# A change to a kernel

A Trainium2 kernel in Tile for eight cores. Each change is traced through the code before it is run; then its result is given, and at the end why.

## The inputs

From the reference program:

~~~python
kernel_name = 'mk_conv_seq_d2_conv_nchw384_ce5685'
~~~

The reference program's inputs, by name, type and shape, before any split over the cores:

~~~text
x: bfloat16 [4, 384, 48, 48]
L0_conv_conv_w: bfloat16 [384, 1, 7, 7]
L0_conv_bn_gamma: bfloat16 [384]
L0_conv_bn_beta: bfloat16 [384]
L0_conv_bn_mean: bfloat16 [384]
L0_conv_bn_var: bfloat16 [384]
L0_conv_ln_gamma: bfloat16 [384]
L0_conv_ln_beta: bfloat16 [384]
L0_conv_qkv_w: bfloat16 [1152, 384]
L0_conv_qkv_b: bfloat16 [1152]
L0_conv_proj_w: bfloat16 [384, 384]
L0_conv_proj_b: bfloat16 [384]
L1_conv_dw_w: bfloat16 [384, 1, 7, 7]
L1_conv_dw_b: bfloat16 [384]
L1_conv_ln_g: bfloat16 [384]
L1_conv_ln_b: bfloat16 [384]
L1_conv_w1: bfloat16 [384, 1536]
L1_conv_b1: bfloat16 [1536]
L1_conv_grn_g: bfloat16 [1536]
L1_conv_grn_b: bfloat16 [1536]
L1_conv_w2: bfloat16 [1536, 384]
L1_conv_b2: bfloat16 [384]
~~~

## The kernel

This version passes the check below.

~~~python
import ml_dtypes
import numpy as np
import concourse.bass as bass
import concourse.tile as tile
from concourse import mybir
from concourse.libnrt import PhysicalAddress, get_dma_mask_from_physical, logical_to_physical_core_id
from concourse.kernels.custom_comms.mesh import tile_mesh_allgather_device
F32 = mybir.dt.float32
BF = mybir.dt.bfloat16
I32 = mybir.dt.int32
AF = mybir.ActivationFunctionType
ALU = mybir.AluOpType
AX = mybir.AxisListType
ET = mybir.EngineType
GROUPS = [list(range(8))]
C, NT, NQ, HD, CH = 384, 2304, 1152, 48, 384
SCALE = HD ** -0.5
SAFE = 60.0
def input_shard_spec():
    return {"x": (("core_a", "core_b"), None, None, None)}
def _bf(a):
    return np.ascontiguousarray(np.asarray(a, dtype=np.float32).astype(ml_dtypes.bfloat16))
def _tables():
    ident = np.eye(128, dtype=np.float32)
    perm = np.zeros((128, 3, 512), np.float32)
    for c in range(C):
        h, d = divmod(c, HD)
        perm[c % 128, c // 128, h * 64 + d] = 1.0
    sel = np.zeros((128, 128), np.float32)
    sel[48, 0:64] = 1.0
    sel[112, 64:128] = 1.0
    m32 = np.zeros((128, 32), np.float32)
    for p in range(128):
        m32[p, p % 32] = 1.0
    blk = np.zeros((128, 32), np.float32)
    blk[0:48, 0::2] = 1.0
    blk[64:112, 1::2] = 1.0
    misc = np.concatenate([ident, sel, m32, blk], axis=1)
    edge = np.zeros((2, 128, 8), np.float32)
    for h in range(2):
        for p in range(128):
            s = p // 32
            for r in range(3):
                edge[h, p, r] = float(h) if r < 3 - s else 1.0
            for r in range(8, 12):
                edge[h, p, r - 5] = float(1 - h) if r >= 11 - s else 1.0
            edge[h, p, 7] = 1.0 if p in (48, 112) else 0.0
    pair = np.zeros((8, 128, 8), np.float32)
    for k in range(8):
        pair[k, :, k] = 1.0
        pair[k, :, k ^ 1] = 1.0
    return misc, perm, edge, pair
def kernel(tc, ins, outs):
    nc = tc.nc
    x = ins["x"]
    out = outs[0]
    misc_n, perm_n, edge_n, pair_n = _tables()
    misc_d = nc.inline_tensor(_bf(misc_n), name="misc_c")
    perm_d = nc.inline_tensor(_bf(perm_n), name="perm_c")
    edge_d = nc.inline_tensor(edge_n, name="edge_c")
    pair_d = nc.inline_tensor(pair_n, name="pair_c")
    zero_d = nc.inline_tensor(_bf(np.zeros((128, 3, 1536))), name="zero_c")
    yland = [nc.dram_tensor(f"yland{i}", [8, 128, CH], BF) for i in range(9)]
    x1d = nc.dram_tensor("x1d", [C, 32, 48], BF)
    pid = nc.partition_id()
    h = pid % 2
    partner = nc.s_assert_within(pid + 1 - 2 * h, 0, 7)
    def crow(j):
        return lin((2 - j) * 8, (2 * j - 2) * 8)
    def lin(a, b):
        return a + h * b if b > 0 else (a if b == 0 else (a + b) + (1 - h) * (-b))
    def gtok(j, dr):
        return lin((16 - 8 * j + dr) * 48, (8 + 16 * j) * 48)
    def ltok(j, dr):
        return lin((16 - 8 * j + dr) * 48, (16 * j - 16) * 48)
    with (
        tc.sbuf_pool(name="sb", bufs=1) as sb,
        tc.sbuf_pool(name="wk", bufs=2) as wk,
    ):
        cur = {}
        pro = tc.psum_pool(name="pp", bufs=7)
        cur["pool"], cur["bufs"] = pro.__enter__(), 7
        def psS():
            return cur["pool"].tile([128, 2, 512], F32, name="psS", bufs=2)
        def psO():
            return cur["pool"].tile([128, 2, 512], F32, name="psO", bufs=1)
        def psM(dt=F32, shape=(128, 512)):
            return cur["pool"].tile(list(shape), dt, name="psM", bufs=cur["bufs"])
        nc.scalar.preload_act_table_set("natural_log_exp_and_others")
        x_sb = sb.tile([128, 3, NQ], BF, name="x_sb")
        x_ot = sb.tile([128, 3, NQ], BF, name="x_ot", tag="x1")
        xr = x[0].rearrange("(t p) h w -> p t (h w)", p=128)
        xg = x[0].rearrange("(g c) h w -> c g (h w)", c=32)
        misc = sb.tile([128, 320], BF, name="misc")
        ident, sel, m32, blk = misc[:, 0:128], misc[:, 128:256], misc[:, 256:288], misc[:, 288:320]
        edge = sb.tile([128, 8], F32, name="edge")
        pairm = sb.tile([128, 8], F32, name="pairm")
        wqkp = sb.tile([128, 3, 3, 512], BF, name="wqkp", tag="tW")
        wqT, wkT, perm = wqkp[:, 0], wqkp[:, 1], wqkp[:, 2]
        qkvw = sb.tile([96, 12, C], BF, name="qkvw", tag="tB")
        pw = sb.tile([128, 3, C], BF, name="pw", tag="pw")
        EARLY = [("L0_conv_ln_gamma", 3), ("L0_conv_ln_beta", 3), ("L0_conv_bn_gamma", 3), ("L0_conv_bn_beta", 3),
                 ("L0_conv_bn_mean", 3), ("L0_conv_bn_var", 3), ("L0_conv_proj_b", 3)]
        LATE = [("L1_conv_dw_b", 3), ("L1_conv_ln_g", 3), ("L1_conv_ln_b", 3), ("L1_conv_b2", 3), ("L1_conv_b1", 12),
                ("L1_conv_grn_g", 12), ("L1_conv_grn_b", 12)]
        PCOL = {}
        n0 = 8
        for nm, k in EARLY:
            PCOL[nm] = n0
            n0 += k
        n1 = 0
        for nm, k in LATE:
            PCOL[nm] = 36 + n1
            n1 += k
        prow0 = sb.tile([n0, 128], BF, name="prow0")
        prow1 = sb.tile([n1, 128], BF, name="prow1")
        prm = sb.tile([128, 36 + n1], F32, name="prm")
        grnb = sb.tile([128, 12], BF, name="grnb")
        vbp = sb.tile([128, 4], BF, name="vbp")
        pb = sb.tile([128, 3], F32, name="pb")
        def load_row(eng, nm, k, t, r0):
            eng.dma_start(out=t[r0 : r0 + k, :], in_=ins[nm].rearrange("(t p) -> t p", p=128))
        nc.vector.memset(prow0[0:8, :], 0.0)
        v_sb = sb.tile([128, 18, 8, 64], BF, name="v_sb", tag="tV")
        pwT = sb.tile([128, 4, C], BF, name="pwT")
        ones = sb.tile([128, 128], BF, name="ones")
        nc.scalar.dma_start(out=misc[:], in_=misc_d[:, :])
        for j in range(3):
            nc.sync.dma_start(out=x_sb[:, :, j * CH : (j + 1) * CH], in_=xr[:, :, bass.ds(gtok(j, 0), CH)])
        def load_taps(w, name, eng):
            t = sb.tile([128, 12, 56], BF, name="taps", tag="taps")
            nc.vector.memset(t[:], 0.0)
            wf = w.rearrange("(g c) o kh kw -> c g (o kh kw)", c=32)
            for s in range(4):
                eng.dma_start(out=t[32 * s : 32 * s + 32, :, 0 : 49 - 7 * s], in_=wf[:, :, 7 * s : 49])
            return t
        taps0 = load_taps(ins["L0_conv_conv_w"], "taps0", nc.scalar)
        nc.scalar.dma_start(out=qkvw[:], in_=ins["L0_conv_qkv_w"].rearrange("(j o) c -> o j c", o=96))
        xsl = []
        def xs_tile():
            t = sb.tile([128, 12, 12, 48], BF, name="xs", tag="xs", bufs=2)
            return t
        def load_xs0(j, engs):
            t = xs_tile()
            for s in range(4):
                if not isinstance(engs, (list, tuple)):
                    engs = [engs] * 4
                eng = engs[s]
                dst = t[32 * s : 32 * s + 32].rearrange("c g h w -> c g (h w)")
                if j < 2:
                    eng.dma_start(out=dst, in_=xg[:, :, bass.ds(gtok(j, s - 3), 576)])
                else:
                    if s < 3:
                        eng.dma_start(out=dst[:, :, 0 : (3 - s) * 48], in_=xg[:, :, bass.ds(h * ((37 + s) * 48), (3 - s) * 48)])
                    eng.dma_start(out=dst[:, :, (3 - s) * 48 : (11 - s) * 48], in_=xg[:, :, bass.ds(h * (40 * 48), 384)])
                    eng.dma_start(out=dst[:, :, (11 - s) * 48 :], in_=xg[:, :, bass.ds(8 * 48 + h * (36 * 48), (s + 1) * 48)])
            return t
        nc.vector.memset(ones[:], 1.0)
        nc.vector.memset(wqkp[:, 0:2], 0.0)
        nc.vector.memset(v_sb[:], 0.0)
        nc.vector.memset(v_sb[:, :, :, 48:49], 1.0)
        nc.vector.memset(pwT[:], 0.0)
        xs00 = load_xs0(0, [nc.sync, nc.scalar, nc.sync, nc.scalar])
        nc.gpsimd.dma_start(out=x_ot[:], in_=xr[:, :, bass.ds((1 - h) * NQ, NQ)])
        nc.gpsimd.dma_start(out=perm, in_=perm_d[:, :, :])
        r0 = 8
        for nm, k in EARLY:
            load_row(nc.sync, nm, k, prow0, r0)
            r0 += k
        qb = ins["L0_conv_qkv_b"]
        for i in range(2):
            nc.sync.dma_start(
                out=prow0[4 * i : 4 * i + 4, :].rearrange("r (s z) -> r s z", s=2)[:, :, 0:48],
                in_=qb[768 * i : 768 * i + 384].rearrange("(r s d) -> r s d", s=2, d=48))
        nc.sync.dma_start(out=edge[:], in_=edge_d[bass.ds(h, 1), :, :].rearrange("a p f -> p (a f)"))
        xs01 = load_xs0(1, nc.sync)
        nc.sync.dma_start(out=pw[:], in_=ins["L0_conv_proj_w"].rearrange("(j o) c -> o j c", o=128))
        nc.sync.dma_start(out=pairm[:], in_=pair_d[bass.ds(pid, 1), :, :].rearrange("a p f -> p (a f)"))
        r0 = 0
        for nm, k in LATE:
            load_row(nc.sync, nm, k, prow1, r0)
            r0 += k
        taps1 = load_taps(ins["L1_conv_dw_w"], "taps1", nc.sync)
        x1v = x1d[:, :, :].rearrange("(t p) h w -> p t (h w)", p=128)
        x1g = x1d[:, :, :].rearrange("(g c) h w -> c g (h w)", c=32)
        nc.sync.dma_start(out=x1v, in_=zero_d[:, :, :])
        eps6 = sb.tile([128, 2], F32, name="eps6")
        nc.vector.memset(eps6[:, 0:1], 1e-6)
        nc.vector.memset(eps6[:, 1:2], 1e-5)
        def P(nm, j):
            return prm[:, PCOL[nm] + j : PCOL[nm] + j + 1]
        def diag_part(wd, taps, k, eng):
            src = taps[:].rearrange("p g (a k) -> p (g a) k", a=2)[:, :, 0:7]
            eng.tensor_tensor(
                wd[:, 6 * k : 6 * k + 6],
                src[:, 6 * k : 6 * k + 6].unsqueeze(3).to_broadcast([128, 6, 7, 32]),
                m32.unsqueeze(1).unsqueeze(1).to_broadcast([128, 6, 7, 32]),
                ALU.mult,
            )
        wd0 = sb.tile([128, 24, 7, 32], BF, name="wd0", tag="wd0")
        for k in range(4):
            diag_part(wd0, taps0, k, nc.vector)
        bn = sb.tile([128, 9], F32, name="bn")
        def params0():
            pt0 = psM(BF, (128, 128))
            nc.tensor.transpose(pt0[:, 0:n0], prow0[:], ident[0:n0, 0:n0])
            nc.vector.tensor_copy(prm[:, 0:n0], pt0[:, 0:n0])
            nc.vector.tensor_copy(vbp[:], prm[:, 4:8])
            c_g, c_b, c_m, c_v = (PCOL["L0_conv_bn_" + n] for n in ("gamma", "beta", "mean", "var"))
            nc.scalar.activation(bn[:, 6:9], prm[:, c_v : c_v + 3], AF.Ln, bias=eps6[:, 1:2])
            nc.scalar.activation(bn[:, 6:9], bn[:, 6:9], AF.Exp, scale=-0.5)
            nc.vector.tensor_mul(bn[:, 0:3], bn[:, 6:9], prm[:, c_g : c_g + 3])
            nc.vector.tensor_mul(bn[:, 6:9], bn[:, 0:3], prm[:, c_m : c_m + 3])
            nc.vector.tensor_sub(bn[:, 3:6], prm[:, c_b : c_b + 3], bn[:, 6:9])
        wvT = sb.tile([128, 3, C], BF, name="wvT")
        def wtrans():
            for t in range(3):
                for i, dst in enumerate((wkT, wqT, wvT)):
                    b0 = {0: 4, 1: 0, 2: 8}[i]
                    pt = psM(BF, (128, 4, 96))
                    for j in range(4):
                        nc.tensor.transpose(pt[:, j, :], qkvw[:, b0 + j, 128 * t : 128 * t + 128], ident[0:96, 0:96])
                    if i < 2:
                        o = dst[:, t, :].rearrange("p (h z) -> p h z", z=64)[:, :, 0:48]
                        nc.scalar.copy(o, pt[:].rearrange("p j (s d) -> p (j s) d", s=2))
                    else:
                        nc.scalar.copy(dst[:, t, :], pt[:].rearrange("p j o -> p (j o)"))
        def run(*micro):
            for m in micro:
                for _, f in m:
                    f()
        class LN:
            def __init__(self, src, dst, gname, bname, main):
                self.src, self.dst, self.g, self.b, self.main = src, dst, gname, bname, main
                self.n = CH
            def s1(self):
                def mm(t):
                    if t == 0:
                        self.mu_ps = psM()
                        if callable(self.src):
                            self.src = self.src()
                    nc.tensor.matmul(self.mu_ps[:, 0:CH], ones[:], self.src[:, t, :], start=(t == 0), stop=(t == 2))
                    if t == 2:
                        mu = wk.tile([128, CH], BF, name="mu")
                        if self.main:
                            nc.vector.tensor_scalar(mu[:], self.mu_ps[:, 0:CH], 1.0 / C, None, ALU.mult)
                        else:
                            nc.scalar.activation(mu[:], self.mu_ps[:, 0:CH], AF.Copy, scale=1.0 / C)
                        self.xc = wk.tile([128, 3, CH], BF, name="xc", bufs=3)
                        nc.vector.tensor_tensor(self.xc[:], self.src, mu[:].unsqueeze(1).to_broadcast([128, 3, CH]), ALU.subtract)
                        self.sq = wk.tile([128, 3, CH], BF, name="sq", bufs=2)
                        if self.main:
                            nc.vector.tensor_tensor(self.sq[:], self.xc[:], self.xc[:], ALU.mult)
                        else:
                            nc.scalar.activation(self.sq[:], self.xc[:], AF.Square)
                return [(200, lambda t=t: mm(t)) for t in range(3)]
            def s2(self):
                def mm(t):
                    if t == 0:
                        self.v_ps = psM()
                    nc.tensor.matmul(self.v_ps[:, 0:CH], ones[:], self.sq[:, t, :], start=(t == 0), stop=(t == 2))
                return [(200, lambda t=t: mm(t)) for t in range(3)]
            def s3(self):
                def f():
                    xc, dst = self.xc, self.dst
                    lnv = wk.tile([128, CH], F32, name="lnv", bufs=1)
                    nc.scalar.activation(lnv[:], self.v_ps[:, 0:CH], AF.Ln, bias=eps6[:, 0:1], scale=1.0 / C)
                    rstd = wk.tile([128, CH], BF, name="rstd")
                    nc.scalar.activation(rstd[:], lnv[:], AF.Exp, scale=-0.5)
                    nc.vector.tensor_tensor(xc[:], xc[:], rstd[:].unsqueeze(1).to_broadcast([128, 3, CH]), ALU.mult)
                    eng = nc.vector if self.main else nc.gpsimd
                    for t in range(3):
                        eng.tensor_scalar(dst[:, t, :], xc[:, t, :], P(self.g, t), P(self.b, t), ALU.mult, ALU.add)
                return [(0, f)]
        WAIT = [(0, None)]
        def mark(k):
            return [(0, k)]
        def after(k, n):
            return [(0, (k, n))]
        def ln_fill(l):
            return l.s1() + mark("a") + after("a", 9) + l.s2() + mark("b") + after("b", 4) + l.s3()
        ORDER = [(0, 3), (1, 3)] + [(a, d) for a in range(2) for d in (2, 4, 1, 5, 0, 6)]
        def conv_part(acc, xin, wd, t, idx):
            av = acc[:, 0:CH].rearrange("p (r w) -> p r w", w=48)
            for i in idx:
                a, d = ORDER[i]
                off = d - 3
                j0, j1 = max(0, -off), 48 - max(0, off)
                for g4 in range(4):
                    g = 4 * t + g4
                    nc.tensor.matmul(
                        av[32 * g4 : 32 * g4 + 32, :, j0:j1],
                        wd[:, 2 * g + a, d, :],
                        xin[:, g, 4 * a : 4 * a + 8, j0 + off : j1 + off],
                        start=(i == 0),
                        stop=(i == len(ORDER) - 1),
                        tile_position=(0, 32 * g4),
                        skip_group_check=True,
                    )
        WARM = 18
        xn = sb.tile([128, 3, NT], BF, name="xn", tag="tA")
        zn = sb.tile([128, 3, NQ], BF, name="zn", tag="tZ")
        q_sb = sb.tile([128, 4, NQ], BF, name="q_sb", tag="tQ")
        k_sb = sb.tile([128, 4, NT], BF, name="k_sb", tag="tK")
        attn = sb.tile([128, 4, NQ], BF, name="attn")
        def sl(c):
            return slice(c * CH, (c + 1) * CH)
        def conv(xin, wd, t, evac):
            box = {}
            def f(i):
                if i == 0:
                    box["acc"] = psM()
                conv_part(box["acc"], xin(), wd, t, (i,))
                if i == 13:
                    evac(box["acc"][:, 0:CH])
            return [(200, lambda i=i: f(i)) for i in range(14)]
        def conv0(xin, zc, t):
            return conv(xin, wd0, t, lambda acc: nc.vector.tensor_scalar(
                zc()[:, t, :], acc, bn[:, t : t + 1], bn[:, 3 + t : 4 + t], ALU.mult, ALU.add))
        def accum(mms, evac):
            box = {}
            def f(i):
                if i == 0:
                    box["acc"] = psM()
                a, b = mms[i]
                nc.tensor.matmul(box["acc"][:, 0:CH], a, b, start=(i == 0), stop=(i == len(mms) - 1))
                if i == len(mms) - 1:
                    evac(box["acc"][:, 0:CH])
            return [(200, lambda i=i: f(i)) for i in range(len(mms))]
        def kproj(r, c, act=False):
            def evac(acc):
                if act:
                    nc.scalar.activation(k_sb[:, r, sl(c)], acc, AF.Identity, bias=edge[:, 7:8])
                else:
                    nc.vector.tensor_scalar(k_sb[:, r, sl(c)], acc, edge[:, 7:8], None, ALU.add)
            return accum([(wkT[:, t, 128 * r : 128 * r + 128], xn[:, t, sl(c)]) for t in range(3)], evac)
        def qproj(r, q):
            ts = [t for t in range(3) if 96 * r < 128 * t + 128 and 96 * r + 96 > 128 * t]
            return accum(
                [(wqT[:, t, 128 * r : 128 * r + 128], xn[:, t, sl(q)]) for t in range(3)]
                + [(perm[:, t, 128 * r : 128 * r + 128], zn[:, t, sl(q)]) for t in ts],
                lambda acc: nc.vector.tensor_scalar(q_sb[:, r, sl(q)], acc, prm[:, r : r + 1], None, ALU.add))
        def vproj(kt):
            return accum(
                [(xn[:, t, 128 * kt : 128 * kt + 128], wvT[:, t, :]) for t in range(3)],
                lambda acc: nc.vector.tensor_copy(v_sb[:, kt, :, 0:48], acc.rearrange("p (h d) -> p h d", d=48)))
        lns = []
        for c in range(6):
            src = x_sb if c < 3 else x_ot
            lns.append(LN(src[:, :, sl(c % 3)], xn[:, :, sl(c)], "L0_conv_ln_gamma", "L0_conv_ln_beta", False))
        NV = 4
        zc0 = wk.tile([128, 3, CH], BF, name="zc")
        lz = LN(zc0[:], zn[:, :, sl(0)], "L0_conv_ln_gamma", "L0_conv_ln_beta", False)
        cv = [conv0(lambda: xs00, lambda: zc0, t) for t in range(3)]
        L = lns
        def kp(c):
            return kproj(0, c, act=True)
        def vp(*ks):
            for k in ks:
                run(vproj(k))
        with tc.manual_schedule(engines={ET.PE}):
            warm = psM()
            for i in range(WARM):
                nc.tensor.matmul(warm[:, 0:512], ones[:], wqkp[:, 0, 0, :], start=True, stop=True)
            wtrans()
            run(L[0].s1(), L[1].s1(), L[0].s2(), L[2].s1())
            params0()
            run(L[0].s3(), L[1].s2(), L[1].s3(), L[2].s2(), L[2].s3(), kp(0), kp(1), cv[0], kp(2), L[3].s1(), cv[1], L[3].s2(), L[3].s3())
            run(L[4].s1(), cv[2], L[4].s2(), L[4].s3(), L[5].s1(), lz.s1(), kp(3), L[5].s2(), kp(4), lz.s2(), lz.s3(), L[5].s3())
            vp(*range(NV))
            run(kp(5), qproj(0, 0))
        w1 = sb.tile([128, 3, 1536], BF, name="w1", tag="tB")
        nc.sync.dma_start(out=w1[:], in_=ins["L1_conv_w1"].rearrange("(t p) f -> p t f", p=128))
        pt1 = psM(BF, (128, 128))
        nc.tensor.transpose(pt1[:, 0:n1], prow1[:], ident[0:n1, 0:n1])
        nc.vector.tensor_copy(prm[:, 36 : 36 + n1], pt1[:, 0:n1])
        nc.vector.tensor_copy(grnb[:], prm[:, PCOL["L1_conv_grn_b"] : PCOL["L1_conv_grn_b"] + 12])
        wd1 = sb.tile([128, 24, 7, 32], BF, name="wd1")
        def pw_tr(r):
            box = {}
            def f(j):
                if j == 0:
                    box["pt"] = psM(BF, (128, 3, 128))
                pt = box["pt"]
                for s in range(2):
                    c0 = 96 * r + 48 * s
                    nc.tensor.transpose(pt[64 * s : 64 * s + 48, j, :], pw[:, j, c0 : c0 + 48], ident)
                if j == 2:
                    for s in range(2):
                        nc.vector.tensor_copy(pwT[64 * s : 64 * s + 48, r, :], pt[64 * s : 64 * s + 48].rearrange("p j o -> p (j o)"))
            return [(200, lambda j=j: f(j)) for j in range(3)]
        def pbias():
            def f():
                acc = psM()
                for t in range(3):
                    for r in range(4):
                        nc.tensor.matmul(acc[:, t : t + 1], pwT[:, r, 128 * t : 128 * t + 128], vbp[:, r : r + 1], start=(r == 0), stop=(r == 3))
                c0 = PCOL["L0_conv_proj_b"]
                nc.vector.tensor_tensor(pb[:], acc[:, 0:3], prm[:, c0 : c0 + 3], ALU.add)
            return [(600, f)]
        x1 = sb.tile([128, 3, NQ], BF, name="x1", tag="x1")
        def proj(q, t):
            return accum(
                [(pwT[:, r, 128 * t : 128 * t + 128], attn[:, r, sl(q)]) for r in range(4)],
                lambda acc: nc.vector.scalar_tensor_tensor(
                    x1[:, t, sl(q)], acc, pb[:, t : t + 1], x_sb[:, t, sl(q)], ALU.add, ALU.add))
        pro.__exit__(None, None, None)
        main = tc.psum_pool(name="ps", bufs=1, reuse_waits="tile")
        cur["pool"], cur["bufs"] = main.__enter__(), 2
        LAG = 2
        NOW = 10 ** 6
        def attention(units, fillers, rate):
            steps = [(q, r, kt) for (q, r) in units for kt in range(18)]
            nst = len(steps)
            flat = [(min(dl, nst - 4), c, f) for dl, m in fillers for c, f in m]
            for k in range(len(flat) - 2, -1, -1):
                flat[k] = (min(flat[k][0], flat[k + 1][0]),) + flat[k][1:]
            cum = [0.0]
            for _, c, _f in flat:
                cum.append(cum[-1] + c)
            marks = {}
            def needed(i):
                best = 0.0
                for k in range(fi, len(flat)):
                    if k + 1 == len(flat) or flat[k + 1][0] != flat[k][0]:
                        best = max(best, (cum[k + 1] - cum[fi]) / max(1, flat[k][0] - i))
                return best
            pend, late = {}, []
            budget, fi, n, av, last, i = 0.0, 0, len(steps), 0, -9, 0
            O = None
            while True:
                if i < n:
                    q, r, kt = steps[i]
                    S = psS()
                    for par in range(2):
                        b = 64 * par
                        for c in range(2):
                            k0 = 128 * kt + 64 * c
                            nc.tensor.matmul(
                                S[64 * c : 64 * c + 64, par, 0:CH],
                                k_sb[b : b + 64, r, k0 : k0 + 64],
                                q_sb[b : b + 64, r, sl(q)],
                                start=True, stop=True, tile_position=(b, 64 * c),
                            )
                    pt = wk.tile([128, 2, CH], BF, name="pt", bufs=6)
                    nc.scalar.activation(pt[:], S[:, :, 0:CH], AF.Exp, scale=SCALE)
                    pend[i] = pt
                done = 0
                while av < n and av <= i - LAG and done < 2:
                    q, r, kt = steps[av]
                    if kt == 0 and i < last + 3:
                        break
                    if kt == 0:
                        O = psO()
                    pt = pend.pop(av)
                    for half in range(2):
                        for par in range(2):
                            nc.tensor.matmul(
                                O[64 * par : 64 * par + 64, half, 0:CH],
                                v_sb[64 * half : 64 * half + 64, kt, 2 * r + par, :],
                                pt[64 * half : 64 * half + 64, par, :],
                                start=(kt == 0), stop=(kt == 17), tile_position=(64 * half, 64 * par),
                            )
                    if kt == 17:
                        last = i
                        o0 = wk.tile([128, CH], F32, name="o0", bufs=1)
                        nc.vector.tensor_copy(o0[:], O[:, 0, 0:CH])
                        ou = wk.tile([128, CH], BF, name="ou")
                        nc.vector.tensor_tensor(ou[:], o0[:], O[:, 1, 0:CH], ALU.add)
                        def norm(q=q, r=r, ou=ou):
                            bc = psM()
                            nc.tensor.matmul(bc[:, 0:CH], sel, ou[:], start=True, stop=True)
                            rec = wk.tile([128, CH], F32, name="rec", bufs=1)
                            nc.vector.reciprocal(rec[:], bc[:, 0:CH])
                            nc.vector.tensor_tensor(attn[:, r, sl(q)], ou[:], rec[:], ALU.mult)
                        late.append((i + 3, norm))
                    av += 1
                    done += 1
                while late and late[0][0] <= i:
                    late.pop(0)[1]()
                budget += max(rate, needed(i))
                if i % 2 == 1 or i >= n or (fi < len(flat) and flat[fi][0] <= i):
                    while fi < len(flat):
                        dl, c, f = flat[fi]
                        if isinstance(f, tuple):
                            if i < marks.get(f[0], -99) + f[1] and i < n and dl > i:
                                break
                        else:
                            if budget < c and i < n and dl > i:
                                break
                            budget -= c
                            if isinstance(f, str):
                                marks[f] = i
                            elif f is not None:
                                f()
                        fi += 1
                    budget = max(min(budget, 300.0), -600.0)
                i += 1
                if av == n and not late and fi == len(flat):
                    break
        bx = {}
        def do(f):
            return (NOW, [(0, f)])
        def mask_slot2(t):
            for i, rr in enumerate((0, 1, 2, 8, 9, 10, 11)):
                nc.gpsimd.tensor_scalar(t[:, :, rr, :], t[:, :, rr, :], edge[:, i : i + 1], None, ALU.mult)
        def start_slot2():
            bx["xs2"] = load_xs0(2, nc.sync)
        def zc_new(k):
            bx["zc%d" % k] = wk.tile([128, 3, CH], BF, name="zc")
        kmx = sb.tile([128, 9], F32, name="kmx")
        bsq = {}
        def bound_sq(i):
            def f():
                t = wk.tile([128, 4, CH], BF, name="bsq", bufs=1)
                src = k_sb[:, :, sl(i)] if i < 6 else q_sb[:, :, sl(i - 6)]
                nc.gpsimd.tensor_tensor(t[:], src, src, ALU.mult)
                bsq[i] = t
            return do(f)
        def bound(i):
            def f():
                acc = psM()
                for r in range(4):
                    nc.tensor.matmul(acc[32 * r : 32 * r + 32, 0:CH], blk, bsq[i][:, r], start=True, stop=True, tile_position=(0, 32 * r))
                nc.vector.reduce_max(kmx[:, i : i + 1], acc[:, 0:CH], axis=AX.X)
            return (NOW, [(200, f)])
        fill = []
        A = lambda m: fill.append((NOW, m))
        fill.append(do(start_slot2))
        fill.append(do(lambda: mask_slot2(bx["xs2"])))
        for kt in range(NV, 18):
            fill.append((kt, vproj(kt)))
        A(mark("k"))
        fill.append(do(lambda: zc_new(1)))
        kq = [[kproj(r, c) for c in range(6)] for r in range(4)]
        for r in range(1, 4):
            for c in range(6):
                fill.append((18 * r + 3 * c - 3, kq[r][c]))
                if c == 0:
                    fill.append((18 * r - 3, qproj(r, 0)))
            if r < 3:
                A(conv0(lambda: xs01, lambda: bx["zc1"], r - 1))
            if r == 3:
                A(conv0(lambda: xs01, lambda: bx["zc1"], 2))
        l1 = LN(lambda: bx["zc1"][:], zn[:, :, sl(1)], "L0_conv_ln_gamma", "L0_conv_ln_beta", True)
        fill += [bound_sq(0)]
        A(l1.s1() + mark("l"))
        for r in range(4):
            A(pw_tr(r))
        A(after("l", 8) + l1.s2() + mark("m"))
        A(pbias())
        A(after("m", 4) + l1.s3() + mark("n"))
        fill += [bound(0), bound_sq(1), do(lambda: zc_new(2))]
        m0 = [conv0(lambda: bx["xs2"], lambda: bx["zc2"], t) for t in range(3)]
        A(after("n", 6))
        fill.append((72 - 2, qproj(0, 1)))
        A(bound(1)[1])
        fill.append(bound_sq(2))
        A(m0[0])
        fill.append(do(lambda: diag_part(wd1, taps1, 0, nc.gpsimd)))
        fill.append((90 - 2, qproj(1, 1)))
        A(bound(2)[1])
        fill.append(bound_sq(3))
        A(m0[1])
        fill.append(do(lambda: diag_part(wd1, taps1, 1, nc.gpsimd)))
        A(bound(3)[1])
        fill.append(bound_sq(4))
        fill.append((108 - 2, qproj(2, 1)))
        A(m0[2])
        l2 = LN(lambda: bx["zc2"][:], zn[:, :, sl(2)], "L0_conv_ln_gamma", "L0_conv_ln_beta", True)
        A(mark("c") + after("c", 3) + l2.s1() + mark("d"))
        A(bound(4)[1])
        fill.append(bound_sq(5))
        fill.append((126 - 2, qproj(3, 1)))
        A(after("d", 8) + l2.s2() + mark("e"))
        A(bound(5)[1])
        A(after("e", 4) + l2.s3() + mark("f"))
        fill.append(do(lambda: diag_part(wd1, taps1, 2, nc.gpsimd)))
        fill.append(do(lambda: diag_part(wd1, taps1, 3, nc.gpsimd)))
        A(after("f", 6))
        fill.append((138, qproj(0, 2)))
        for r in range(1, 4):
            A(qproj(r, 2))
        fill += [bound_sq(6)]
        A(mark("g") + after("g", 7))
        fill += [bound(6), bound_sq(7)]
        A(mark("g2") + after("g2", 7))
        fill += [bound(7), bound_sq(8)]
        A(mark("g3") + after("g3", 7))
        A(bound(8)[1])
        bad_i = sb.tile([1, 1], I32, name="bad_i")
        def verdict():
            mm = wk.tile([128, 4], F32, name="mm")
            nc.vector.reduce_max(mm[:, 0:1], kmx[:, 0:6], axis=AX.X)
            nc.vector.reduce_max(mm[:, 1:2], kmx[:, 6:9], axis=AX.X)
            nc.vector.tensor_tensor(mm[:, 2:3], mm[:, 0:1], mm[:, 1:2], ALU.mult)
            ind = wk.tile([128, 1], BF, name="ind")
            nc.vector.tensor_scalar(ind[:], mm[:, 2:3], float((SAFE / SCALE) ** 2), None, ALU.is_lt)
            acc = psM()
            nc.tensor.matmul(acc[0:1, 0:1], ind[:], ones[:, 0:1], start=True, stop=True)
            nc.vector.tensor_scalar(bad_i[:], acc[0:1, 0:1], -1.0, 128.0, ALU.mult, ALU.add)
        fill.append((NOW, [(300, verdict)]))
        UNITS = [(q, r) for q in range(3) for r in range(4)]
        FIRST = 9
        with tc.manual_schedule(engines={ET.PE, ET.Activation, ET.Pool}):
            attention(UNITS[:FIRST], fill, 200.0)
        bad = nc.values_load(bad_i[0:1, 0:1], min_val=0, max_val=128)
        with tc.If(bad > 0):
            for r in range(4):
                for qt in range(9):
                    qs = slice(qt * 128, qt * 128 + 128)
                    mc = wk.tile([128, 128], BF, name="mc")
                    nc.vector.memset(mc[:], 0.0)
                    for s in range(2):
                        b = 64 * s
                        mx = wk.tile([128, 8], F32, name="mx")
                        for c in range(6):
                            acc = psM()
                            nc.tensor.matmul(acc[:, 0:CH], q_sb[b : b + 64, r, qs], k_sb[b : b + 64, r, sl(c)], start=True, stop=True, tile_position=(b, 0))
                            nc.vector.reduce_max(mx[:, c : c + 1], acc[:, 0:CH], axis=AX.X)
                        nc.vector.reduce_max(mx[:, 6:7], mx[:, 0:6], axis=AX.X)
                        nc.vector.tensor_scalar(mc[:, 48 + b : 49 + b], mx[:, 6:7], -1.0, None, ALU.mult)
                    acc = psM()
                    nc.tensor.matmul(acc[:, 0:128], mc[:], ident, start=True, stop=True)
                    nc.vector.tensor_tensor(q_sb[:, r, qs], q_sb[:, r, qs], acc[:, 0:128], ALU.add)
            attention(UNITS[:FIRST], [], 0.0)
        ss = sb.tile([128, 3, 12], F32, name="ss")
        yn = sb.tile([128, 3, NQ], BF, name="yn", tag="tZ")
        def x1_store(q):
            nc.sync.dma_start(out=x1v[:, :, bass.ds(ltok(q, 3), CH)], in_=x1[:, :, sl(q)])
        def load_xs1(q):
            t = xs_tile()
            for s in range(4):
                nc.sync.dma_start(out=t[32 * s : 32 * s + 32].rearrange("c g h w -> c g (h w)"),
                                  in_=x1g[:, :, bass.ds(ltok(q, s), 576)])
            return t
        def patch_xs1(t):
            for s in range(4):
                (nc.sync, nc.scalar)[s % 2].dma_start(
                    out=t[32 * s : 32 * s + 32].rearrange("c g h w -> c g (h w)")[:, :, bass.ds(h * 384, 192)],
                    in_=x1g[:, :, bass.ds(lin(8 * 48 + s * 48, 384), 192)])
        def own_xs1(t):
            for s in range(4):
                (nc.sync, nc.scalar)[s % 2].dma_start(
                    out=t[32 * s : 32 * s + 32].rearrange("c g h w -> c g (h w)")[:, :, (3 - s) * 48 : (11 - s) * 48],
                    in_=x1g[:, :, bass.ds(ltok(2, 3), 384)])
        bnd = sb.tile([128, 2, 3, 144], BF, name="bnd", tag="pw")
        evh = sb.tile([128, 8, 864], BF, name="evh", tag="tA")
        xs1 = {}
        def halo():
            nc.gpsimd.tensor_copy(bnd[:, 0], x1[:, :, 0:144])
            nc.gpsimd.tensor_copy(bnd[:, 1], x1[:, :, 240:384])
            tile_mesh_allgather_device(tc, evh[:], bnd[:].rearrange("p a b c -> p (a b c)"), "R p f -> S p R f", replica_groups=GROUPS)
            ev = evh[:].rearrange("p r (e x) -> p (r e) x", e=2)
            nc.sync.dma_start(out=x1v[:, :, bass.ds(lin(27 * 48, -27 * 48), 144)],
                              in_=ev[:, bass.ds(partner * 2 + h, 1), :].rearrange("p e (t n) -> p (e t) n", t=3))
        zb = {}
        def zc_get(q):
            if q not in zb:
                zb[q] = wk.tile([128, 3, CH], BF, name="zc")
            return zb[q]
        def conv1(q, t):
            return conv(lambda: xs1[q], wd1, t, lambda acc: nc.vector.tensor_scalar(
                zc_get(q)[:, t, :], acc, P("L1_conv_dw_b", t), None, ALU.add))
        fill = []
        for q in (0, 1):
            for t in range(3):
                fill.append((3 + 3 * q + t, proj(q, t)))
            fill.append((8, [(0, lambda q=q: x1_store(q))]))
            if q == 0:
                fill.append((8, [(0, halo)]))
        fill.append((9, [(0, lambda: xs1.update({0: load_xs1(0)}))]))
        fill.append((9, [(0, lambda: xs1.update({1: load_xs1(1)}))]))
        fill.append((9, mark("h")))
        fill.append((NOW, after("h", 24)))
        for t in range(3):
            fill.append((NOW, conv1(0, t)))
        lb = LN(lambda: zc_get(0)[:], yn[:, :, sl(0)], "L1_conv_ln_g", "L1_conv_ln_b", True)
        fill.append((NOW, ln_fill(lb)))
        w2 = sb.tile([128, 12, C], BF, name="w2", tag="tW")
        nc.sync.dma_start(out=w2[:], in_=ins["L1_conv_w2"].rearrange("(t p) f -> p t f", p=128))
        with tc.manual_schedule(engines={ET.PE, ET.Activation}):
            attention(UNITS[FIRST:], fill, 200.0)
        hha = sb.tile([128, 6, NQ], BF, name="hha", tag="tK")
        hhb = sb.tile([128, 6, NQ], BF, name="hhb", tag="tV")
        H = lambda f, s: (hha if f < 6 else hhb)[:, f % 6, s]
        junk = sb.tile([128, CH], BF, name="junk")
        def mlp1(q, fs):
            for f in fs:
                def evac(acc, f=f):
                    nc.scalar.activation(H(f, sl(q)), acc, AF.Gelu, bias=P("L1_conv_b1", f))
                    nc.vector.scalar_tensor_tensor(
                        junk[:], H(f, sl(q)), 1.0, H(f, sl(q)), ALU.mult, ALU.mult, accum_out=ss[:, q, f : f + 1])
                run(accum([(w1[:, t, 128 * f : 128 * f + 128], yn[:, t, sl(q)]) for t in range(3)], evac))
        main.__exit__(None, None, None)
        tail = tc.psum_pool(name="pt", bufs=8, reuse_waits="tile")
        cur["pool"], cur["bufs"] = tail.__enter__(), 8
        l1b = [None] + [LN(lambda q=q: zc_get(q)[:], yn[:, :, sl(q)], "L1_conv_ln_g", "L1_conv_ln_b", True) for q in (1, 2)]
        with tc.manual_schedule(engines={ET.PE}):
            mlp1(0, range(0, 4))
            for t in range(3):
                run(proj(2, t))
            x1_store(2)
            xs1[2] = load_xs1(2)
            patch_xs1(xs1[1])
            mlp1(0, range(4, 12))
            for t in range(3):
                run(conv1(1, t))
            run(conv1(2, 0), l1b[1].s1(), conv1(2, 1), l1b[1].s2(), l1b[1].s3(), conv1(2, 2))
            mlp1(1, range(0, 4))
            run(l1b[2].s1())
            mlp1(1, range(4, 8))
            run(l1b[2].s2(), l1b[2].s3())
            mlp1(1, range(8, 12))
            mlp1(2, range(12))
        gs = sb.tile([128, 12], F32, name="gs")
        nc.vector.tensor_tensor(gs[:], ss[:, 0], ss[:, 1], ALU.add)
        nc.vector.tensor_tensor(gs[:], gs[:], ss[:, 2], ALU.add)
        evg = sb.tile([128, 8, 12], F32, name="evg")
        tile_mesh_allgather_device(tc, evg[:], gs[:], "R p f -> S p R f", replica_groups=GROUPS)
        gt = sb.tile([128, 8, 12], F32, name="gt")
        nc.vector.tensor_tensor(gt[:], evg[:], pairm[:].unsqueeze(2).to_broadcast([128, 8, 12]), ALU.mult)
        gx = sb.tile([128, 12], F32, name="gx")
        nc.vector.reduce_sum(gx[:], gt[:].rearrange("p r f -> p f r"), axis=AX.X)
        nc.scalar.activation(gx[:], gx[:], AF.Sqrt)
        onef = sb.tile([128, 128], F32, name="onef")
        nc.vector.memset(onef[:], 1.0)
        gm_ps = psM()
        nc.tensor.matmul(gm_ps[:, 0:12], onef[:], gx[:], start=True, stop=True)
        gm = sb.tile([128, 1], F32, name="gm")
        nc.vector.reduce_sum(gm[:], gm_ps[:, 0:12], axis=AX.X)
        nc.vector.tensor_scalar(gm[:], gm[:], 1.0 / 1536, 1e-6, ALU.mult, ALU.add)
        nc.vector.reciprocal(gm[:], gm[:])
        cg = PCOL["L1_conv_grn_g"]
        mul = sb.tile([128, 12], F32, name="mul")
        nc.vector.scalar_tensor_tensor(mul[:], gx[:], gm[:], prm[:, cg : cg + 12], ALU.mult, ALU.mult)
        nc.vector.tensor_scalar(mul[:], mul[:], 1.0, None, ALU.add)
        w2s = sb.tile([128, 12, C], BF, name="w2s", tag="wd0")
        for f in range(12):
            nc.vector.tensor_scalar(w2s[:, f, :], w2[:, f, :], mul[:, f : f + 1], None, ALU.mult)
        b2 = sb.tile([128, 3], F32, name="b2")
        for t in range(3):
            acc = psM()
            for f in range(12):
                nc.tensor.matmul(acc[:, 0:1], w2[:, f, 128 * t : 128 * t + 128], grnb[:, f : f + 1], start=(f == 0), stop=(f == 11))
            nc.vector.tensor_tensor(b2[:, t : t + 1], acc[:, 0:1], P("L1_conv_b2", t), ALU.add)
        y = sb.tile([128, 3, 3, CH], BF, name="y", tag="tQ")
        PIECES = [(q, t) for q in range(3) for t in range(3)]
        for q, t in PIECES:
            run(accum(
                [(w2s[:, f, 128 * t : 128 * t + 128], H(f, sl(q))) for f in range(12)],
                lambda acc, q=q, t=t: nc.vector.scalar_tensor_tensor(
                    y[:, q, t], acc, b2[:, t : t + 1], x1[:, t, sl(q)], ALU.add, ALU.add)))
        ob = out[:, :, :, :].rearrange("b (t c) (e h) w -> t b e c (h w)", e=2, t=3)
        lands = [yl[:, :, :] for yl in yland]
        with tc.collective(replica_groups=GROUPS, shared_outs=lands, sems=len(PIECES)) as cc:
            for arm in tc.SwitchCoreId([ET.Pool, ET.SP], n=128):
                me = arm.logical % 8
                base = arm.logical - me
                def phys(r):
                    return logical_to_physical_core_id(base + r, arm.node_id_4, trn_type="TRN2")
                if me:
                    dst = PhysicalAddress.from_phys(phys(0), node_id=arm.node_id_4)
                    mask = get_dma_mask_from_physical(arm.pa.phys, phys(0))
                    for k, (q, t) in enumerate(PIECES):
                        cc.remote_dma(yland[k][me], y[:, q, t], remote_sem=cc.sems[k], pid=dst.pnc, routing_id=dst.rid, dma_engine_mask=mask)
                else:
                    cc.wait_entry_barrier(synchronizes=lands)
                    total = sum(get_dma_mask_from_physical(phys(r), phys(0)).bit_count() for r in range(1, 8))
                    for k, (q, t) in enumerate(PIECES):
                        nc.sync.dma_start(out=yland[k][0], in_=y[:, q, t])
                        cc.wait_inc(cc.sems[k], total, acquire=[lands[k]])
                        for e in range(2):
                            c0 = (16 - 8 * q + e * (16 * q - 16)) * 48
                            nc.sync.dma_start(
                                out=ob[t, :, e, :, c0 : c0 + CH],
                                in_=lands[k].rearrange("(b e) c n -> e b c n", e=2)[e])
        tail.__exit__(None, None, None)
~~~

## The check

Each version is built for the chip and then run in the instruction-level simulator with its race detector on. The run must end, and the outputs must be finite and agree with the reference within bounds. A version can fail by a data race, a semaphore race, a deadlock, NaN or inf, wrong values, a read of memory that it has not written, or a refusal by the build. The simulator fills memory that was never written with NaN and refuses most reads of bytes that still belong to an earlier tile. Tile gives a tile its slot at its first write; tiles of one tag take their slots in the order in which the code first writes them, while other ready work may be reordered; a deadlock over slots is found when the kernel is built. The race detector takes semaphore waits and drains, with what follows from them, as order. Queue order serves between TensorE's matmuls and transposes, except in the row-tile case below; on another engine it does not order a compute instruction's write after an earlier compute instruction's read, whatever the distance. It also counts as data races, when nothing orders them, two engines on one PSUM bank and 32-partition quadrant, reads included; two matmuls from different row tiles of one tiling mode into one bank and quadrant; and two Pool instructions in which different Q7 cores both read or both write the same 16 partitions, the cores being counted from each operand's start partition. A wait on an engine's compute instruction covers its earlier compute instructions. Most reads of SBUF or PSUM bytes last written under another tensor's name are refused, padding included.

## Change 1, to the kernel above

~~~diff
--- before.py
+++ after.py
@@ -471,7 +471,8 @@
                             bc = psM()
                             nc.tensor.matmul(bc[:, 0:CH], sel, ou[:], start=True, stop=True)
                             rec = wk.tile([128, CH], F32, name="rec", bufs=1)
-                            nc.vector.reciprocal(rec[:], bc[:, 0:CH])
+                            for u in range(0, CH, 96):
+                                nc.vector.reciprocal(rec[:, u : u + 96], bc[:, u : u + 96])
                             nc.vector.tensor_tensor(attn[:, r, sl(q)], ou[:], rec[:], ALU.mult)
                         late.append((i + 3, norm))
                     av += 1
@@ -532,62 +533,67 @@
             fill.append((kt, vproj(kt)))
         A(mark("k"))
         fill.append(do(lambda: zc_new(1)))
-        kq = [[kproj(r, c) for c in range(6)] for r in range(4)]
-        for r in range(1, 4):
-            for c in range(6):
-                fill.append((18 * r + 3 * c - 3, kq[r][c]))
-                if c == 0:
-                    fill.append((18 * r - 3, qproj(r, 0)))
-            if r < 3:
-                A(conv0(lambda: xs01, lambda: bx["zc1"], r - 1))
-            if r == 3:
-                A(conv0(lambda: xs01, lambda: bx["zc1"], 2))
         l1 = LN(lambda: bx["zc1"][:], zn[:, :, sl(1)], "L0_conv_ln_gamma", "L0_conv_ln_beta", True)
-        fill += [bound_sq(0)]
-        A(l1.s1() + mark("l"))
+        l2 = LN(lambda: bx["zc2"][:], zn[:, :, sl(2)], "L0_conv_ln_gamma", "L0_conv_ln_beta", True)
+        B = lambda d, m: fill.append((d, m))
+        def kc(r, *cs):
+            for c in cs:
+                B(18 * r + 3 * c - 3, kproj(r, c))
+        def wd1_part(k):
+            fill.append(do(lambda: diag_part(wd1, taps1, k, nc.gpsimd)))
+        B(15, qproj(1, 0))
+        kc(1, 0, 1, 2)
+        A(conv0(lambda: xs01, lambda: bx["zc1"], 0))
+        kc(1, 3, 4, 5)
+        B(33, qproj(2, 0))
+        kc(2, 0, 1, 2)
+        A(conv0(lambda: xs01, lambda: bx["zc1"], 1))
+        kc(2, 3, 4, 5)
+        A(conv0(lambda: xs01, lambda: bx["zc1"], 2))
+        B(51, qproj(3, 0) + l1.s1() + mark("l"))
+        kc(3, 0, 1, 2)
+        A(after("l", 7) + l1.s2() + mark("m"))
+        kc(3, 3, 4)
+        A(after("m", 4) + l1.s3() + mark("n"))
+        kc(3, 5)
+        fill += [bound_sq(0), do(lambda: zc_new(2))]
+        m0 = [conv0(lambda: bx["xs2"], lambda: bx["zc2"], t) for t in range(3)]
         for r in range(4):
             A(pw_tr(r))
-        A(after("l", 8) + l1.s2() + mark("m"))
-        A(pbias())
-        A(after("m", 4) + l1.s3() + mark("n"))
-        fill += [bound(0), bound_sq(1), do(lambda: zc_new(2))]
-        m0 = [conv0(lambda: bx["xs2"], lambda: bx["zc2"], t) for t in range(3)]
-        A(after("n", 6))
-        fill.append((72 - 2, qproj(0, 1)))
-        A(bound(1)[1])
+        B(70, qproj(0, 1))
+        A(bound(0)[1])
+        fill.append(bound_sq(1))
+        A(m0[0])
+        wd1_part(0)
+        B(86, qproj(1, 1) + bound(1)[1])
         fill.append(bound_sq(2))
-        A(m0[0])
-        fill.append(do(lambda: diag_part(wd1, taps1, 0, nc.gpsimd)))
-        fill.append((90 - 2, qproj(1, 1)))
+        A(m0[1])
+        wd1_part(1)
         A(bound(2)[1])
         fill.append(bound_sq(3))
-        A(m0[1])
-        fill.append(do(lambda: diag_part(wd1, taps1, 1, nc.gpsimd)))
-        A(bound(3)[1])
+        B(104, qproj(2, 1))
+        B(110, m0[2])
+        A(mark("c") + after("c", 2))
+        B(116, l2.s1() + mark("d") + bound(3)[1])
         fill.append(bound_sq(4))
-        fill.append((108 - 2, qproj(2, 1)))
-        A(m0[2])
-        l2 = LN(lambda: bx["zc2"][:], zn[:, :, sl(2)], "L0_conv_ln_gamma", "L0_conv_ln_beta", True)
-        A(mark("c") + after("c", 3) + l2.s1() + mark("d"))
-        A(bound(4)[1])
+        A(pbias())
+        B(121, qproj(3, 1))
+        A(after("d", 7) + bound(4)[1])
         fill.append(bound_sq(5))
-        fill.append((126 - 2, qproj(3, 1)))
-        A(after("d", 8) + l2.s2() + mark("e"))
+        B(126, l2.s2() + mark("e") + after("e", 4) + l2.s3() + mark("f") + after("f", 5))
+        B(133, qproj(0, 2))
         A(bound(5)[1])
-        A(after("e", 4) + l2.s3() + mark("f"))
-        fill.append(do(lambda: diag_part(wd1, taps1, 2, nc.gpsimd)))
-        fill.append(do(lambda: diag_part(wd1, taps1, 3, nc.gpsimd)))
-        A(after("f", 6))
-        fill.append((138, qproj(0, 2)))
-        for r in range(1, 4):
-            A(qproj(r, 2))
+        B(136, qproj(1, 2))
+        B(139, qproj(2, 2))
+        B(142, qproj(3, 2))
         fill += [bound_sq(6)]
-        A(mark("g") + after("g", 7))
-        fill += [bound(6), bound_sq(7)]
-        A(mark("g2") + after("g2", 7))
-        fill += [bound(7), bound_sq(8)]
-        A(mark("g3") + after("g3", 7))
-        A(bound(8)[1])
+        B(146, after("f", 15) + bound(6)[1])
+        fill += [bound_sq(7), (146, mark("g2"))]
+        wd1_part(2)
+        B(151, after("g2", 5) + bound(7)[1])
+        fill += [bound_sq(8), (151, mark("g3"))]
+        wd1_part(3)
+        B(156, after("g3", 5) + bound(8)[1])
         bad_i = sb.tile([1, 1], I32, name="bad_i")
         def verdict():
             mm = wk.tile([128, 4], F32, name="mm")
~~~

### Trace

1. The diff, in order.
 - `norm`: one `reciprocal` becomes four 96-column pieces. It touches `rec` (bufs=1) and the `psM` tile `bc`.
 - Filler list: `kq` goes and `kc`, `B` and `wd1_part` arrive. `l2` is built earlier, deadlines and marks change, and l1's `s1`/`s2`/`s3` sit among the `kproj(3, c)` items. This touches `psM` (bufs=2 in the main pool), `bsq` (bufs=1), `zc`, `xc`, `sq`, `wd1`, `k_sb`, `q_sb`, `zn`, `kmx`.

2. Reciprocal pieces. `range(0, CH, 96)` gives 0, 96, 192, 288, so all 384 columns of `rec` are written before `tensor_tensor(attn...)` reads them. The source is PSUM and the engine is VectorE, which may read it. Tile orders the accesses. Closed.

3. Is any work lost or doubled?
 - `kc` covers r = 1..3 with c = 0..5 once each; r = 0 comes from `kp`.
 - `qproj` appears for (1..3,0), (0..3,1), (0..3,2), and (0,0) is in the prologue.
 - `bound` 0..8, `bound_sq` 0..8, `wd1_part` 0..3, four `pw_tr`, one `pbias`, six convs and both LNs are present. Complete.

4. Producers before readers.
 - `bound_sq(0)` reads all r of `k_sb` and follows `kc(3, 5)`. `bound_sq(7)` follows `qproj(3, 1)`, and `bound_sq(8)` follows `qproj(3, 2)`.
 - `l1.s1()` follows the three convs into `zc1`; `l2.s1()` follows `m0[2]`.
 - `qproj(0, 1)` follows `l1.s3()`, and `qproj(0, 2)` follows `l2.s3()`.
 - Steps 18, 72, 90, 108, 126 and 144 first use q tiles whose deadlines are 15, 70, 86, 104, 121 and 133.
 - Nothing is read early.

5. `bsq` has one slot. In the list `bound(i)` always precedes `bound_sq(i+1)`, so each release is emitted before the next write. `wd1_part(k)` binds its own k. Pool operands all start at partition 0. No fault here.

6. `psM` has two slots in the main pool: `cur["bufs"] = main.__enter__(), 2`. An `accum` holds one slot from its i == 0 matmul to its evacuation. `norm` takes another whenever it fires. Does anything hold a third? `s2` allocates `self.v_ps`, and only `s3`, after an `after(...)` mark, reads it: `nc.scalar.activation(lnv[:], self.v_ps...)`. Between the two, `v_ps` owns a slot. The old list put only `pbias()` there for l1, and one `bound(5)` for l2, each a single indivisible item. The new list puts `kc(3, 3, 4)` there, which is three separate matmul items per kproj. Question: can `norm` fire inside one of these?

7. When `norm` fires. The kt == 17 product of unit 0 (step 17) is emitted at i = 19 because of `av <= i - LAG`, so `late` holds 22. The next unit resumes at i = 22 and catches up two per step. Step 35 is finished at 37, giving 40. Step 53 is finished at 55, so unit 2's `norm` fires at i = 58, before that step's fillers.

8. Where the fillers stand, in units of 200. The first 14 `vproj` (42), `qproj(1,0)` (5) and `kproj(1,0)` (3) are due by 15. `needed(0)` is 10000/15 = 667. Odd steps emit 6, 7, 8, 6, 7, 8, 6 for i = 1..13. At i = 15 the budget is 970: two finish this group and two start `kproj(1,1)`, leaving 170.

9. Positions counted from after `kproj(1,0)`: k13 ends at 23 (due 24), k20 at 37 (33), k23 at 60 (42), conv t=2 at 80, `qproj(3,0)` at 84, `l1.s1` at 87, k30 at 90 (51), k31 at 93 (54), k32 at 96 (57), `l1.s2` at 99, k33 at 102 (60), k34 at 105 (63), k35 at 108 (66), the `pw_tr` items and `qproj(0,1)` at 124 (70).
 - After i = 15, 17, 19, 21, 23 the position is 2, 8, 13, 19, 26, with budget 52 at the end.
 - From there the group due at 51 sets the rate: i = 25 → 31, 27 → 35, 29 → 40, 31 → 45, 33 → 50, 35 → 55, 37 → 60, 39 → 65 (budget 10).
 - i = 41 → 69, 43 → 74, 45 → 79, 47 → 84 (budget 137). At i = 49 the budget is 1137: five units, position 89. `mark("l")` is therefore set at 49.

10. The crossing.
 - i = 50 adds 350 and i = 51 adds 368 (the group due at 70), giving 855: four units, position 93, budget 55.
 - i = 52 and 53 add 344 and 365, giving 764: three units, position 96, budget 164. `after("l", 7)` needs i ≥ 56 and is due at 60, so it stops there.
 - i = 55 stops again and the budget is clamped to 300. i = 56 adds 28·200/14 = 400; the step is even, so nothing is emitted. i = 57 adds 28·200/13 = 431, giving 1131.
 - At i = 57 the mark opens. `l1.s2` takes 600, leaving 531, and `mark("m")` is set to 57. Two matmuls of `kproj(3,3)` leave 131, below 200. Its third matmul is left for later.

11. At i = 58 `norm` runs `bc = psM()` and its matmul. One slot belongs to `v_ps`, whose only reader `Ln` comes after `after("m", 4)`, so at i ≥ 61. The other belongs to the accumulator of `kproj(3,3)`, whose last matmul and evacuation come after `bc`. The block is under `tc.manual_schedule(engines={ET.PE, ET.Activation, ET.Pool})`, so PE keeps the written order: the third matmul of `kproj(3,3)` stands behind the `bc` matmul. `bc` needs one of the two slots freed. The accumulator needs a PE instruction behind `bc`. `Ln` stands on ScalarE behind the exps of steps 59 to 61, which need S matmuls also behind `bc` on PE. That is a cycle with no way out.

12. Could a third bank exist? `psS` takes 2×2 banks, `psO` 2 and `psM` 2, which fills the 8 banks the Trainium skill's PSUM page gives. The tag is fixed at two buffers. No escape.

13. l2 later: `s2`, `mark("e")`, `after`, `s3` have nothing between them, so a `norm` near 130 finds a slot. That place is sound.

14. Weighing. Values, operands and producers hold. The `psM` cycle at i = 58 follows from the deterministic emission order and does not depend on timing. The forecast is a deadlock over slots, found while the kernel is built.

Verdict before the run: it deadlocks (chance of passing: 4 in 100).

### Result

The version deadlocked.

~~~text
concourse.bass_interp.DeadlockException: Deadlock detected!
Tile evh_6996 (needed by I-7061, InstRemoteDMABroadcastHostgenTriggerAnt from custom_comms/mesh.py::135) is waiting for a slot of tag 'tA' of pool 'sb' (bufs=1); all of that tag's slots are held by xn_216.
Tile w2_6997 (needed by I-6998, InstDMACopy from kernel.py::687) is waiting for a slot of tag 'tW' of pool 'sb' (bufs=1); all of that tag's slots are held by wqkp_139.
Tile bsq_1956 (needed by I-1957, InstTensorTensor from kernel.py::518) is waiting for a slot of tag 'bsq' (without tag= or offset=, a tile's tag is its name) of pool 'wk' (bufs=1); all of that tag's slots are held by bsq_1817.
Tile psM_1752 (needed by I-1753, InstMatmult from kernel.py::472) is waiting for a slot of tag 'psM' (without tag= or offset=, a tile's tag is its name) of pool 'ps' (bufs=2); all of that tag's slots are held by psM_1729, psM_1733.
If the tiles on a line above must be live at the same time, raise bufs= for their tag or give some of them another tag.
Core 0, ins I-1755, InstReciprocal from kernel.py::475 deadlocked waiting for instruction I-1753, InstMatmult from kernel.py::472 to complete in instruction I-1755
Core 0, ins I-1756, InstReciprocal from kernel.py::475 deadlocked waiting for instruction I-1753, InstMatmult from kernel.py::472 to complete in instruction I-1756
Core 0, ins I-1756, InstReciprocal from kernel.py::475 deadlocked waiting for instruction I-1755, InstReciprocal from kernel.py::475 to start in instruction I-1756
Core 0, ins I-1757, InstReciprocal from kernel.py::475 deadlocked waiting for instruction I-1756, InstReciprocal from kernel.py::475 to start in instruction I-1757
Core 0, ins I-1758, InstReciprocal from kernel.py::475 deadlocked waiting 
~~~

## Trying a fix

Steps 6 to 11 found it. The message's psM_1752, wanted by the matmul at kernel.py::472, is step 11's `bc`; holders psM_1729 and psM_1733 are likely `v_ps` and the `kproj(3,3)` accumulator. `kc(3, 3, 4)` must leave the span from `l1.s2()` to `l1.s3()`.

~~~diff
--- before.py
+++ after.py
@@ -553,6 +553,6 @@
         B(51, qproj(3, 0) + l1.s1() + mark("l"))
         kc(3, 0, 1, 2)
+        kc(3, 3, 4)
         A(after("l", 7) + l1.s2() + mark("m"))
-        kc(3, 3, 4)
         A(after("m", 4) + l1.s3() + mark("n"))
         kc(3, 5)
~~~

Between `l1.s2()` and `l1.s3()` only `norm` can now take a `psM` tile, so `v_ps` and `bc` fit the two slots; kproj(3,3) and kproj(3,4) are evacuated before `v_ps` opens. No pool grows. `l1.s3()` stays ahead of `qproj(0, 1)`, due at 70, and `kproj(3, 5)` keeps its deadline of 66. The l2 span already holds nothing else. The remaining risk is a fault elsewhere in the reordered list that the early deadlock hid. Chance of passing: 88 in 100.

The patched version passed the check.

The run confirms that the patched order builds and passes; it was not run on a chip. For the check the patch cures the fault. It gives up `kproj(3, 3)` and `kproj(3, 4)` as work between l1's `s2` and `s3`; the rest of the change stays, and the code shows no other span to mend. The forecast's "are evacuated before `v_ps` opens" is too strong: both evacuations are issued earlier, but with two slots only `kproj(3, 3)`'s must be over. `bc` can wait for the other, since that needs no later PE instruction.

## Why change 1 failed

The deciding rule is in the code: `psM` has two buffers in the main pool and `manual_schedule` fixes PE order, so a third tile must not be asked for while both holders need PE instructions written later. The kernel before the change had only `pbias()` as PE filler between l1's `s2` and `s3`, a single indivisible item that `norm` could not split.

On a chip. The build stops while the instructions are being ordered, so no program exists and nothing reaches a chip.

The trace in hindsight. The forecast was right, and for the real cause. Steps 10 and 11 decided it. Recounting the budgets gives the same deciding positions. Step 8 has a false number, though. At i = 14 and 15 the group due at 24 asks for more (25 units over 10 and then 9 steps: 500 and 556) than the 400 the trace took from the group due at 15. The budget at i = 15 is therefore 1226, not 970: six units go out, the position is 4 and 26 is left. So some positions that step 9 gives between i = 15 and i = 39 are off by one or two units, its budgets are off too (those at i = 47 and 49 are about 15 lower than it says), and the budgets at i = 51 and 53 in step 10 are 840 and 749, not 855 and 764. The positions agree again from i = 41, and the clamp to 300 at i = 55 removes the remaining difference, so the forecast is not touched.

Step 13 calls l2 sound. The patched version leaves that span as it was and passes, which agrees with it. The values of the failing version itself were never run; those of the patched version passed.

To carry over. When filler work is reordered under a fixed PE order, count the slots of a shared PSUM tag whose release still needs a PE instruction written later, at each point where an inserted helper such as `norm` may take one, including accumulations split over several filler items.
